# A change to a kernel

A Trainium2 kernel in raw Bass. Each change is traced through the code before it is run; then its result is given, and at the end why.

## The inputs

From the reference program:

~~~python
kernel_name = 'mk_perceiver_d1_seqx_r4_5c6122'
~~~

The reference program's inputs, by name, type and shape:

~~~text
x: float32 [8, 64, 256]
ctx_1024: float32 [8, 1601, 256]
L0_xattn_Wq: float32 [256, 256]
L0_xattn_bq: float32 [256]
L0_xattn_Wk: float32 [256, 256]
L0_xattn_bk: float32 [256]
L0_xattn_Wv: float32 [256, 256]
L0_xattn_bv: float32 [256]
L0_xattn_Wo: float32 [256, 256]
L0_xattn_bo: float32 [256]
L0_attn_key: float32 [4, 512, 256]
L0_attn_value: float32 [4, 512, 256]
L0_attn_in_proj_weight: float32 [768, 256]
L0_attn_out_proj_weight: float32 [256, 256]
L0_ffn_Wg: float32 [256, 8]
L0_ffn_bg: float32 [8]
L0_ffn_W1: float32 [8, 256, 1024]
L0_ffn_b1: float32 [8, 1024]
L0_ffn_W2: float32 [8, 1024, 256]
L0_ffn_b2: float32 [8, 256]
~~~

## The kernel

This version passes the check below. Parts that the changes do not touch are left out, as marked.

~~~python
from contextlib import ExitStack
import concourse.bass as bass
from concourse import mybir
F32 = mybir.dt.float32
F32R = mybir.dt.float32r
BF16 = mybir.dt.bfloat16
ACT = mybir.ActivationFunctionType
ALU = mybir.AluOpType
AX = mybir.AxisListType
P = 128
B, Q, D = 8, 64, 256
S = 1601
H, DK = 16, 16
DC = D // P
HG = P // DK
G = H // HG
PAIRS = HG // 2
TOK = B * Q
TT = TOK // P
KT = -(-S // P)
ROWS = [min(P, S - P * k) for k in range(KT)]
CW = 402
CH = [0, 400, 800, S - CW]
NC = len(CH)
EDGE = [0] + [c + CW for c in CH]
ROW_TILES = 2
RT = P // ROW_TILES
RH = HG // ROW_TILES
E, HID = 8, 1024
HC = HID // P
EPS = 1e-5
SCALE = 0.25
FAR = -1e30
STEPS = 2 * KT
CONST_DMAS, LATE_DMAS = 2, 7
CONSTS_MADE = 3
RING_BANKS = range(2, 7)
LATE_BANKS = range(4, 7)
SUM_PIECES = 4
K_UNITS = G * NC
PIECES = 4
PIECE = DC * HID // PIECES
K_AT = {k: [k] for k in range(K_UNITS)}
V_AT = {3: [0, 1]} | {k: [k - 2] for k in range(4, KT)}
def in_order(counts):
    return {k: range(sum(n for j, n in counts.items() if j < k), sum(n for j, n in counts.items() if j <= k))
            for k in counts}
M_PAIRS = K_UNITS * PAIRS // ROW_TILES
M_AT = in_order({1: 2, 2: 2, 3: 2, 4: 1, 5: 2, 6: 2, 7: 1, 8: 2, 9: 2})
SPLIT_AT = {2: (1, 3), 6: (2, 0), 8: (2, 1), 11: (2, 2)}
FIRST_ORDER = [
# ... lines 52 to 57 left out
    [("M", 8), ("M", 9), ("K", 6), ("V", 3)],
    [("M", 10), ("M", 11), ("K", 7), ("V", 4)],
    [("M", 12), ("M", 13), ("V", 5), ("V", 6), ("M", 14), ("M", 15)],
    [("V", 7), ("V", 8), ("V", 9), ("X", 0), ("X", 1), ("V", 10)],
]
FIRST_STEPS = len(FIRST_ORDER)
FIRST_SPLIT = {1: [(0, 1)], 2: [(0, 2)], 4: [(0, 3)], 9: [(1, 0)]}
FIRST_V_SPLIT_AT = 2
SPLIT_BY_POOL = [(0, 2), (0, 3)]
WARM_UP = (6, 12)
FIRST_TILE_SPLIT = {0: (1, 1), 1: (1, 2)}
REST_STATS_AT = 0
REST_CHAIN = {3: ["p1"], 5: ["r1"], 6: ["p2"], 8: ["r2"], 9: ["p3"], 11: ["r3"]}
SHIFT_AT = KT - 1
FIND_SHIFT_AT = KT - 3
OWN_V = {0: 11, 1: 12}
LAST_V_AT = 1
CHAIN_AT = {3: ["y1"], 5: ["xt1"], 6: ["qk", "v"], 8: ["s0"], 10: ["st00", "st01"], 12: ["s1"], 13: ["st10", "st11"],
            15: ["o0"], 16: ["o1"], 18: ["y2"], 20: ["xt2"], 21: ["router"], 24: ["gt"], 25: ["b2"]}
CHAIN_AT_LAST = {2: ["y1"], 4: ["xt1"], 5: ["qk", "v"], 7: ["s0"], 8: ["st00", "st01"], 10: ["s1"],
                 11: ["st10", "st11"], 12: ["o0", "o1"], 14: ["y2"], 16: ["xt2"], 17: ["router"], 19: ["gt"],
                 20: ["b2"]}
CHAIN_ALONE = {1: ["y1"], 2: ["xt1"], 3: ["qk"], 5: ["s0", "s1", "v"], 6: ["st00", "st01"], 7: ["st10", "st11"],
               8: ["o0", "o1"], 9: ["y2"], 11: ["xt2"], 12: ["router"], 15: ["gt"], 16: ["b2"]}
ALONE_BANKS = [6, 2, 7, 3]
DONE_TILES = TT - 1
FIRST_HIDDEN = {0: [0, 1], 1: [2], 3: [3, 4], 9: [5, 6], 11: [7]}
FIRST_SPLIT_H = {0: [0, 1], 2: [2], 6: [3], 7: [4], 10: [5], 11: [6], 12: [7]}
FIRST_OUTPUT = {1: [0], 2: [1], 8: [2, 3, 4], 11: [5], 12: [6, 7]}
SECOND_HI_AT, SECOND_LO_AT = 4, 7
EXP_FROM, EXP_TO = 5, (7, 12)
LAST_ROWS_AT = 13
SPLIT_W_AT = [5, 6, 7, 8, 9, 10, 11, 12]
def both_tiles(pairs):
    return [("M", ROW_TILES * u + r) for u in pairs for r in range(ROW_TILES)]
READ_BY_ACT = {"p1", "p2", "p3", "v", "V", "VL", "X", "xt1", "qk", "st00", "st01", "st10", "st11", "xt2", "router", "gt"}
class Units:
    def __init__(self, before, batch_after, chain, own=True, after_shift=len(V_AT[SHIFT_AT]), banks=RING_BANKS,
                 late_banks=None):
        chain = chain or {}
        self.chain = chain
        self.after_shift = after_shift
        self.before = before
        self.at = {}
# ... lines 102 to 112 left out
        self.bank = [late_banks[n % len(late_banks)] if late_banks and n >= self.early else banks[n % len(banks)]
                     for n in range(len(order))]
    def counts(self, n):
        a = sum(self.by_act[:n])
        return n, a, n - a
    def bank_of(self, n):
        return self.bank[n]
    def total(self):
        return self.counts(len(self.by_act))
    def wait_filled(self, eng, sem, n):
        eng.wait_ge(sem, self.before[0] + n + 1)
    def wait_read_act(self, eng, by_act, kind):
        n = next(n for s in range(STEPS) for n, k, _ in self.at[s] if k == kind)
        eng.wait_ge(by_act, self.before[1] + self.counts(n + 1)[1])
    def wait_shift(self, eng, by_act, bi):
        if bi == 0:
            eng.wait_ge(by_act, self.before[1] - self.after_shift)
        else:
            n = max(n for s in range(KT) for n, kind, _ in self.at[s] if kind == "X")
            eng.wait_ge(by_act, self.before[1] + self.counts(n + 1)[1])
    def wait_keys(self, eng, by_dve, bi):
        if bi == 0:
            eng.wait_ge(by_dve, self.before[2])
        else:
            n = max(n for s in range(KT) for n, kind, _ in self.at[s] if kind == "K")
            eng.wait_ge(by_dve, self.before[2] + self.counts(n + 1)[2])
    def wait_free(self, eng, by_act, by_dve, n):
        same = [m for m in range(n) if self.bank[m] == self.bank[n]]
        if not same:
            if n == 0 and not (isinstance(self.before[1], int) and self.before[1] == 0):
                eng.wait_ge(by_act, self.before[1])
                eng.wait_ge(by_dve, self.before[2])
            return
        a, d = self.counts(same[-1] + 1)[1:]
        if self.by_act[same[-1]]:
            eng.wait_ge(by_act, self.before[1] + a)
        else:
            eng.wait_ge(by_dve, self.before[2] + d)
    def wait_early(self, eng, by_act, by_dve):
        a, d = self.counts(self.early)[1:]
        eng.wait_ge(by_act, self.before[1] + a)
        eng.wait_ge(by_dve, self.before[2] + d)
def alternate(a, b):
    row = []
    while a or b:
        row += a[:1] + b[:1]
        a, b = a[1:], b[1:]
    return row
def step_units(k, own, following, chain):
    m = both_tiles(M_AT.get(k, [])) if following else []
    if following and k == SHIFT_AT:
        m = [("X", g) for g in range(G)]
    others = [("K", u) for u in K_AT.get(k, [])] if following else []
    others += [(c, 0) for c in chain]
    row = m + others
    ahead = len(m[:ROW_TILES])
    row += [("VL", OWN_V[k])] if own and k in OWN_V else []
    row += [("V", u) for u in V_AT.get(k, [])] if following else []
    return ahead, row
def unit_of_max(u):
    c, rest = divmod(u, G * PAIRS)
    g, rest = divmod(rest, PAIRS)
    i, r = divmod(rest, ROW_TILES)
    width = EDGE[c + 1] - EDGE[c]
    return c, g, r * (PAIRS // ROW_TILES) + i, width + width % 2
def add(a, b, times=1):
    return tuple(x + times * y for x, y in zip(a, b))
def runs():
# ... lines 181 to 183 left out
        row = [u for kind, n in units for u in (both_tiles([n]) if kind == "M" else [(kind, n)])]
        prologue.at[s] = [(len(order) + i, *r) for i, r in enumerate(row)]
        order += [kind for kind, _ in row]
    prologue.by_act = [k in READ_BY_ACT for k in order]
    prologue.bank = [RING_BANKS[n % len(RING_BANKS)] for n in range(len(order))]
    first = Units(prologue.total(), 2, REST_CHAIN, after_shift=1)
    start = add(first.before, first.total())
    middle_total = Units(start, 2, CHAIN_AT).total()
    def middle(t):
        return Units(add(start, middle_total, t - 1), 2, CHAIN_AT)
    last = Units(add(start, middle_total, TT - 2), 1, CHAIN_AT_LAST, late_banks=LATE_BANKS)
    tail = Units(add(last.before, last.total()), 0, CHAIN_ALONE, False, banks=ALONE_BANKS)
    return prologue, first, middle, last, tail
PROLOGUE, FIRST, MIDDLE, LAST, TAIL = runs()
def perceiver_kernel(nc, x, ctx_t, w_t, wg_t, biases, bo_row, bg_row, w1, b1, w2, b2, eye, masks, causal, out):
    stack = ExitStack()
    with stack:
        def sem(name):
            return stack.enter_context(nc.semaphore(name))
        def sb(name, shape, dt=F32, where=stack):
            return where.enter_context(nc.sbuf_tensor(name, shape, dt))
# ... lines 205 to 207 left out
        ones_f = sb("ones_f", [P, P])
# ... lines 209 to 216 left out
        bo_all = sb("bo_all", [1, D])
# ... lines 218 to 221 left out
        x_all = sb("x_all", [P, TT, D])
# ... lines 223 to 225 left out
        w_sb = sb("w_sb", [P, 6, DC, D])
        causal_sb = sb("causal_sb", [P, Q])
        causal_bf = sb("causal_bf", [P, Q], BF16)
        o_t = sb("o_t", [P, G, P])
# ... lines 230 to 253 left out
        earlier = sb("earlier", [P, E, E])
# ... lines 255 to 295 left out
        bank = stack.enter_context(nc.psum_tensor("bank", [P, 8, 512], F32))
        O = 7
# ... lines 298 to 310 left out
        xn_ready = sem("xn_ready")
# ... lines 312 to 325 left out
        read_dve = sem("read_dve")
# ... lines 327 to 345 left out
        tile_done = sem("tile_done")
        w_in = [sem(f"w_in{i}") for i in range(2)]
        w_hi_done = sem("w_hi_done")
        w_split = sem("w_split")
        h_psum = sem("h_psum")
        h_ready = sem("h_ready")
        h_split = sem("h_split")
        y_chunk = sem("y_chunk")
        y_taken = sem("y_taken")
        stored = sem("stored")
        block = stack.enter_context(nc.Block())
        def chunk_of_all(e, c):
            return (e + 1) * HC + c
        def score_bank(b, k):
            return ROW_TILES * (k % 2) if isinstance(b, int) and b == B - 1 else 0
        def is_first(b):
            return isinstance(b, int) and b == 0
        def split_lo(engine, eng, b, c):
            eng.wait_ge(ctx_hi_done, b * NC + c + 1)
            engine.tensor_tensor(ctx_lo[:, :, EDGE[c]:EDGE[c + 1]], ctx_raw[:, c % 2, :, 0:EDGE[c + 1] - EDGE[c]],
                                 ctx_hi[:, :, EDGE[c]:EDGE[c + 1]].bitcast(F32),
                                 ALU.subtract).then_inc(ctx_lo_done, 1)
# ... lines 368 to 381 left out
        def _(sp):
            sp.dma_start(x_all[:, 0:1, :], x[:, 0:1, :]).then_inc(x_in, 16)
            def load(b, c):
                if not (is_first(b) and c < 2):
                    sp.wait_ge(ctx_lo_done, b * NC + c - 1)
                sp.dma_start(ctx_raw[:, c % 2, :, 0:EDGE[c + 1] - EDGE[c]],
                             ctx_t[b, :, :, EDGE[c]:EDGE[c + 1]]).then_inc(ctx_in[c % 2], 16)
            def load_expert(e, i):
                sp.dma_start(raw_sb[i][:, 0], w1[e]).then_inc(w_in[i], 16)
                sp.dma_start(raw_sb[i][:, 1], w2[e]).then_inc(w_in[i], 16)
            sp.dma_start(ident[:, :], eye).then_inc(consts_in, 16)
            sp.dma_start(bias_sb[:, :, :], biases).then_inc(consts_in, 16)
            load(0, 0)
            sp.dma_start(w_raw[:, 0], w_t[:, 6]).then_inc(k_weights_in, 16)
            sp.dma_start(w_sb[:, 0], w_t[:, 0]).then_inc(weights_in, 16)
            load(0, 1)
            sp.dma_start(w_raw[:, 1], w_t[:, 7]).then_inc(v_weights_in, 16)
            for dst, src in ((bo_sb[:, :], bo_row), (bg_sb[:, :], bg_row), (wg_sb[:, :, :], wg_t),
                             (b1_sb[:, :, :], b1), (b2_sb[:, :], b2), (causal_sb[:, :], causal)):
                sp.dma_start(dst, src).then_inc(late_in, 16)
            load(0, 2)
            sp.dma_start(x_all[:, 1:TT, :], x[:, 1:TT, :]).then_inc(rest_in, 16)
            load(0, 3)
            sp.dma_start(w_sb[:, 1:6], w_t[:, 1:6]).then_inc(late_in, 16)
            for c in range(NC):
                load(1, c)
            with sp.Fori(1, TT) as t:
                for bi in range(2):
                    for c in range(NC):
                        load(2 * t + bi, c)
            sp.wait_ge(scores_done, (B - 1) * KT + LAST_V_AT + 2)
            load_expert(0, 0)
            load_expert(1, 1)
            with sp.Fori(1, E // 2) as p:
                for i in range(2):
                    sp.wait_ge(w_split, (2 * p + i - 1) * 2 * PIECES)
                    load_expert(2 * p + i, i)
            sp.wait_ge(y_taken, E)
            sp.dma_start(out, x_all[:, :, :]).then_inc(stored, 16)
            sp.wait_ge(stored, 16)
        @block.gpsimd
        def _(pool):
            nc.gpsimd.memset(zero[:, :], 0.0).then_inc(consts_made, 1)
            nc.gpsimd.memset(neg_half[:, :], -0.5).then_inc(exponent_made, 1)
            nc.gpsimd.memset(ones_bf[:, :], 1.0).then_inc(consts_made, 1)
            nc.gpsimd.memset(ones_f[:, :], 1.0).then_inc(consts_made, 1)
            pool.dma_start(mask_sb[:, :], masks).then_inc(mask_in, 16)
            pool.wait_ge(exponent_made, 1)
            def inverse_root(n, first=0, width=1):
                pool.wait_ge(stats_ready, n)
                at = slice(first, first + width)
                nc.gpsimd.tensor_tensor(rstd[:, at], var_eps[:, at], neg_half[:, at],
                                        ALU.pow).then_inc(rstd_ready, 1)
            inverse_root(1)
            pool.wait_ge(weights_hi_done, 2)
            pool.wait_ge(kv_weights_split, 1)
            nc.gpsimd.tensor_tensor(wv_lo[:, :, :], w_raw[:, 1], wv_hi[:, :, :].bitcast(F32),
                                    ALU.subtract).then_inc(kv_weights_split, 1)
            for b, c in SPLIT_BY_POOL:
                pool.wait_ge(ctx_lo_done, b * NC + c)
                split_lo(nc.gpsimd, pool, b, c)
            pool.wait_ge(consts_made, CONSTS_MADE)
            pool.wait_ge(rstd_ready, 1)
            def tile(t, more, chain):
                for s in range(STEPS):
                    bi, k = divmod(s, KT)
                    b = 2 * t + bi
                    if not more == bi == 1:
                        sum_probabilities(nc.gpsimd, pool, b, k, s, SUM_PIECES)
                    if t == 0 and s == REST_STATS_AT:
                        inverse_root(2, 1, TT - 1)
                    if "y1" in chain.get(s, []):
                        inverse_root(2 * t + 1)
                    if "y2" in chain.get(s, []):
                        inverse_root(2 * t + 2)
            tile(0, 2, {})
            for t in range(1, TT - 1):
                tile(t, 2, CHAIN_AT)
            tile(TT - 1, 1, CHAIN_AT_LAST)
            inverse_root(2 * TT + 1)
            inverse_root(2 * TT + 2)
        @block.scalar
        def _(act):
            def split_hi(b, c):
                act.wait_ge(ctx_in[c % 2], 16 * (2 * b + c // 2 + 1))
                nc.scalar.activation(ctx_hi[:, :, EDGE[c]:EDGE[c + 1]], ctx_raw[:, c % 2, :, 0:EDGE[c + 1] - EDGE[c]],
                                     ACT.Copy).then_inc(ctx_hi_done, 1)
            def queries_hi(src, t):
                for g in range(G):
                    nc.scalar.activation(q_hi[:, 2 * t:2 * t + 2, g, :],
                                         src[:, g * P:g * P + P].rearrange("p (b q) -> p b q", b=2),
                                         ACT.Identity, bias=bias_sb[:, 0, g:g + 1]).then_inc(q_hi_done, 1)
            def unit(units, n, kind, u, t, b, parity):
                if kind[0] == "r" and kind != "router":
                    units.wait_filled(act, filled, n)
                    queries_hi(bank[:, units.bank_of(n), :], int(kind[1]))
                    return
                if kind == "M" or kind in ("y1", "s0", "s1", "o0", "o1", "y2", "b2"):
                    return
                src = bank[:, units.bank_of(n), :]
                units.wait_filled(act, filled, n)
                if kind == "K":
                    c, g = divmod(u, G)
                    nc.scalar.activation(k_hi[parity][:, g, EDGE[c]:EDGE[c + 1]], src[:, EDGE[c] - CH[c]:CW],
                                         ACT.Identity, bias=bias_sb[:, 1, g:g + 1]).then_inc(k_hi_done, 1)
                elif kind in ("V", "VL"):
                    nc.scalar.activation(v_sb[0:ROWS[u], u * D:u * D + D], src[0:ROWS[u], 0:D],
                                         ACT.Copy).then_inc(read_act, 1)
                elif kind == "X":
                    nc.scalar.activation(shift_rows[:, parity, u, :], src, ACT.Copy,
                                         scale=1.0 / RT).then_inc(read_act, 1)
                elif kind == "xt1" or kind[0] == "p":
                    nc.scalar.activation(xn_t[:, :, :].rearrange("p c n -> p (c n)"), src[:, 0:D],
                                         ACT.Copy).then_inc(read_act, 1)
                elif kind == "qk":
                    nc.scalar.activation(k2_t[:, :, :], src[:, G * P:2 * G * P].rearrange("p (g n) -> p g n", g=G),
                                         ACT.Copy)
                    nc.scalar.activation(q2_t[:, :, :], src[:, 0:G * P].rearrange("p (g n) -> p g n", g=G),
                                         ACT.Copy, scale=SCALE).then_inc(read_act, 1)
                elif kind == "v":
                    nc.scalar.activation(v2[:, :], src[:, 0:D], ACT.Copy).then_inc(read_act, 1)
                elif kind.startswith("st"):
                    bi, g = int(kind[2]), int(kind[3])
                    rows = slice(bi * Q, bi * Q + Q)
                    nc.scalar.activation(probs2[rows, g * 512:g * 512 + 512], src[rows, :], ACT.Exp)\
                        .then_inc(read_act, 1)
                elif kind == "xt2":
                    nc.scalar.activation(xn_t[:, :, :].rearrange("p c n -> p (c n)"), src[:, 0:D],
                                         ACT.Copy).then_inc(read_act, 1)
                    act.wait_ge(read_act, units.before[1] + units.counts(n + 1)[1])
                    nc.scalar.activation(xn2_hi[:, :, bass.ds(t * P, P)], xn_t[:, :, :], ACT.Copy)\
                        .then_inc(xn2_hi_done, 1)
                elif kind == "router":
                    act.wait_ge(negmax_ready, t + 1)
                    nc.scalar.activation(logits[:, :], src[:, 0:E], ACT.Exp, bias=row_max[:, :],
                                         accum_out=row_sum[:, :]).then_inc(read_act, 1)
                elif kind == "gt":
                    nc.scalar.activation(gates_t[:, :], src[0:E, 0:P], ACT.Copy).then_inc(read_act, 1)
            def step(units, s, t, b, parity):
                for n, kind, u in units.at[s]:
                    if not (kind == "X" and units is not PROLOGUE):
                        unit(units, n, kind, u, t, b, parity)
            def prepare(k):
                for b, c in FIRST_SPLIT.get(k, []):
                    split_hi(b, c)
                if k == FIRST_V_SPLIT_AT:
                    act.wait_ge(v_weights_in, 16)
                    weights_hi(1, wv_hi)
                step(PROLOGUE, k, 0, 0, 0)
            def weights_hi(w, dst):
                nc.scalar.activation(dst[:, :, :], w_raw[:, w], ACT.Copy).then_inc(weights_hi_done, 1)
# ... lines 533 to 546 left out
            def split_w(i, count, j):
                w, part = divmod(j, PIECES)
                if j == 0:
                    act.wait_ge(w_in[i], count)
                at = slice(part * PIECE, part * PIECE + PIECE)
                nc.scalar.activation(w_hi[i][:, w, at], raw_sb[i][:, w, at], ACT.Copy).then_inc(w_hi_done, 1)
            def gelu(e, c, n, at, width, wait):
                act.wait_ge(h_psum, n + 1)
                if wait:
                    act.wait_ge(h_split, n - 1)
                nc.scalar.activation(h_raw[:, c % 2, 0:width], bank[:, at, 0:width],
                                     ACT.Gelu, bias=b1_sb[:, bass.ds(e, 1), c:c + 1].rearrange("p a b -> p (a b)"))\
                    .then_inc(h_ready, 1)
# ... lines 560 to 586 left out
            def alone(s):
                for m, kind, u in TAIL.at[s]:
                    unit(TAIL, m, kind, u, TT - 1, B, 0)
            def use_table(function):
                nc.scalar.activation(warm[:, :], zero[:, :], function)
# ... lines 592 to 603 left out
            def last_rows():
                for c in range(HC):
                    alone(LAST_ROWS_AT + c)
                    gelu(0, c, chunk_of_all(0, c), c % 3, P, True)
                    if c < PIECES:
                        split_w(1, 32, PIECES + c)
            def experts(p, more):
                for i in range(2):
                    e = 2 * p + i
                    if is_first(e):
                        last_rows()
                        continue
                    for c in range(HC):
                        if is_first(p) and c < 2:
                            alone(LAST_ROWS_AT + HC + c)
                        gelu(e, c, chunk_of_all(e, c), c % 4, TOK, True)
                        if i == 0 or more:
                            if c == PIECES:
                                act.wait_ge(y_chunk, chunk_of_all(e, 0))
                            split_w((i + 1) % 2, 32 * (p + 1 + i), c)
            experts(0, True)
# ... lines 625 to 628 left out
        def _(dve):
            links = [0, 0]
            def link(ins):
                links[0] += 1
                ins.then_inc(dve_step, 1)
                dve.wait_ge(dve_step, links[1] + links[0])
            def statistics(src, at=0):
                link(nc.vector.bn_stats(stats[:, at, :], src))
                nc.vector.memset(unused[:, :], 0.0)
                link(nc.vector.bn_aggr(mean_var[:, at, :], stats[:, at, :]))
            def normalize(dst, src, n, done, at=0):
                dve.wait_ge(rstd_ready, n)
                nc.vector.tensor_scalar(dst, src, mean_var[:, at, 0:1], rstd[:, at:at + 1], ALU.subtract,
                                        ALU.mult).then_inc(done, 1)
            def own_heads(src, read, count):
                both = src.rearrange("p (w s q) -> p w s q", w=2 * G, s=2)
                link(nc.vector.tensor_scalar(odd, both[:, :, 1, :], mask_sb[:, HG + 1:HG + 2], None, ALU.mult))
                nc.vector.scalar_tensor_tensor(out=own, in0=both[:, :, 0, :], scalar=mask_sb[:, HG:HG + 1],
                                               in1=odd, op0=ALU.mult, op1=ALU.add).then_inc(read, 1)
                dve.wait_ge(read, count)
            def divide_heads(dst, done):
                link(nc.vector.reciprocal(own[:, G:2 * G, :], own[:, G:2 * G, :]))
                nc.vector.tensor_tensor(dst, own[:, 0:G, :], own[:, G:2 * G, :], ALU.mult).then_inc(done, 1)
            def on_diagonal(dst, values, done):
                nc.vector.tensor_tensor(dst, ident[:, :].unsqueeze(1).broadcast_to([P, G * PAIRS, P]),
                                        values.unsqueeze(2).broadcast_to([P, G * PAIRS, P]), ALU.mult).then_inc(done, 1)
            def spread_own_queries(bi, dst):
                nc.vector.tensor_tensor(
                    dst[:, :, :, :], q2_t[:, :, bi * Q:bi * Q + Q].unsqueeze(2).broadcast_to([P, G, HG, Q]),
                    mask_sb[:, 0:HG].unsqueeze(1).unsqueeze(3).broadcast_to([P, G, HG, Q]),
                    ALU.mult).then_inc(qbd2_ready, 1)
            def spread_queries(b, parity, which=None):
                mask = row_mask[:, :].unsqueeze(1).unsqueeze(3).broadcast_to([P, G, RH, Q])
                for part, dst, done in ((q_hi, qbd_hi, qbd_hi_ready), (q_lo, qbd_lo, qbd_ready)):
                    if which and dst is not which:
                        continue
                    values = part[:, bass.ds(b, 1)].rearrange("p b g q -> p (b g) q").bitcast(F32)
                    nc.vector.tensor_tensor(dst[:, parity], values.unsqueeze(2).broadcast_to([P, G, RH, Q]),
                                            mask, ALU.mult).then_inc(done, 1)
            def queries_lo(src, t, done):
                dve.wait_ge(q_hi_done, G * t + G)
                for g in range(G):
                    nc.vector.scalar_tensor_tensor(
                        out=q_lo[:, 2 * t:2 * t + 2, g, :], in0=src[:, g * P:g * P + P].rearrange("p (b q) -> p b q", b=2),
                        scalar=bias_sb[:, 0, g:g + 1], in1=q_hi[:, 2 * t:2 * t + 2, g, :].bitcast(F32), op0=ALU.add,
                        op1=ALU.subtract).then_inc(q_split if g < G - 1 else done, 1)
            def unit(units, n, kind, u, t, b, parity):
                src = bank[:, units.bank_of(n), :]
                if kind[0] == "r" and kind != "router":
                    queries_lo(src, int(kind[1]), read_dve)
                    return
                if kind == "K":
                    c, g = divmod(u, G)
                    dve.wait_ge(k_hi_done, b * K_UNITS + u + 1)
                    nc.vector.scalar_tensor_tensor(
                        out=k_lo[parity][:, g, EDGE[c]:EDGE[c + 1]], in0=src[:, EDGE[c] - CH[c]:CW],
                        scalar=bias_sb[:, 1, g:g + 1], in1=k_hi[parity][:, g, EDGE[c]:EDGE[c + 1]].bitcast(F32),
                        op0=ALU.add, op1=ALU.subtract).then_inc(read_dve, 1)
                elif kind == "router":
                    units.wait_filled(dve, filled, n)
                    nc.vector.tensor_reduce(row_max[:, :], src[:, 0:E], AX.X, ALU.max, negate=True)\
                        .then_inc(negmax_ready, 1)
                elif kind == "xt2":
                    dve.wait_ge(xn2_hi_done, t + 1)
                    nc.vector.tensor_tensor(xn2_lo[:, :, bass.ds(t * P, P)], xn_t[:, :, :],
                                            xn2_hi[:, :, bass.ds(t * P, P)].bitcast(F32), ALU.subtract)\
                        .then_inc(xn2_split, 1)
                if kind in READ_BY_ACT or kind == "K":
                    return
                units.wait_filled(dve, filled, n)
                if kind == "M":
                    c, g, j, width = unit_of_max(u)
                    nc.vector.tensor_reduce(maxes[:, g * PAIRS + j, c:c + 1], src[:, 0:width], AX.X,
                                            ALU.max).then_inc(read_dve, 1)
                elif kind in ("y1", "y2"):
                    x_tile = x_all[:, bass.ds(t, 1), :].rearrange("p a n -> p (a n)")
                    nc.vector.tensor_tensor(x1[:, :], src[:, 0:D], x_tile if kind == "y1" else x1[:, :],
                                            ALU.add).then_inc(read_dve, 1)
                elif kind in ("s0", "s1"):
                    nc.vector.tensor_tensor(masked[:, :, :], src.rearrange("p (n k) -> p n k", k=Q),
                                            causal_sb[:, :].unsqueeze(1).broadcast_to([P, G * PAIRS, Q]),
                                            ALU.add).then_inc(read_dve, 1)
                elif kind in ("o0", "o1"):
                    bi = int(kind[1])
                    own_heads(src, read_dve, units.before[2] + units.counts(n + 1)[2])
                    divide_heads(o2_t[:, :, bi * Q:bi * Q + Q], o2_ready)
                elif kind == "b2":
                    x_tile = x_all[:, bass.ds(t, 1), :].rearrange("p a n -> p (a n)")
                    nc.vector.tensor_tensor(x_tile, x1[:, :], src[:, 0:D], ALU.add).then_inc(read_dve, 1)
                    nc.vector.memset(unused[:, :], 0.0).then_inc(tile_done, 1)
            def after_units(units, s, *kinds):
                for n, kind, _ in units.at[s]:
                    if kinds and kind not in kinds:
                        continue
                    if kind in ("y1", "y2", "s0", "s1"):
                        dve.wait_ge(read_dve, units.before[2] + units.counts(n + 1)[2])
                    if kind in ("y1", "y2"):
                        statistics(x1[:, :])
                        nc.vector.tensor_scalar(var_eps[:, 0:1], mean_var[:, 0, 1:2], EPS, None,
                                                ALU.add).then_inc(stats_ready, 1)
                    elif kind in ("s0", "s1"):
                        link(nc.vector.tensor_reduce(neg_max2[:, :], masked[:, :, :], AX.X, ALU.max, negate=True))
# ... lines 731 to 747 left out
            def chain_between(units, s, t):
# ... lines 749 to 761 left out
                if "router" in before:
                    route(units, t)
            def variances(first, last):
                for t in range(first, last):
                    statistics(x_all[:, t, :], t)
                nc.vector.tensor_scalar(var_eps[:, first:last], mean_var[:, first:last, 1], EPS, None,
                                        ALU.add).then_inc(stats_ready, 1)
            dve.wait_ge(x_in, 16)
            variances(0, 1)
            normalize(xn[:, :], x_all[:, 0, :], 1, xn_ready)
            def find_shift():
                link(nc.vector.tensor_reduce(neg_max[:, :], maxes[:, :, :], AX.X, ALU.max, negate=True))
                on_diagonal(shift[:, :, :], neg_max[:, :], shift_ready)
            def prepare(k):
                if k == FIRST_STEPS - 1:
                    dve.wait_ge(read_dve, PROLOGUE.total()[2])
                    find_shift()
                    queries_lo(bank[:, 1, :], 0, q_split)
                    dve.wait_ge(q_split, G)
                    spread_queries(0, 0, qbd_lo)
                for b, c in FIRST_SPLIT.get(k, []):
                    if (b, c) not in SPLIT_BY_POOL:
                        split_lo(nc.vector, dve, b, c)
                for n, kind, u in PROLOGUE.at[k]:
                    unit(PROLOGUE, n, kind, u, 0, 0, 0)
# ... lines 787 to 805 left out
            def split_w(i, n, j):
                w, part = divmod(j, PIECES)
                at = slice(part * PIECE, part * PIECE + PIECE)
                dve.wait_ge(w_hi_done, n + 1)
                nc.vector.tensor_tensor(w_lo[i][:, w, at], raw_sb[i][:, w, at], w_hi[i][:, w, at].bitcast(F32),
                                        ALU.subtract).then_inc(w_split, 1)
            last_rest = max(n for s in range(KT) for n, kind, _ in FIRST.at[s] if kind[0] == "r")
            rest_queries_read = FIRST.before[2] + FIRST.counts(last_rest + 1)[2]
            def tile(t, units, more, chain):
                for s in range(STEPS):
# ... lines 816 to 819 left out
                    if k == 0 and more > bi:
                        if not is_first(b):
                            dve.wait_ge(scores_done, b * KT)
                            dve.wait_ge(q_split, G + TT - 1)
                            dve.wait_ge(read_dve, rest_queries_read)
                        spread_queries(b + 1, (bi + 1) % 2)
                    if k == 1 and not is_first(b):
# ... lines 827 to 829 left out
                    if k == FIND_SHIFT_AT and more > bi:
                        n = max(n for j in range(s) for n, kind, _ in units.at[j] if kind == "M")
                        dve.wait_ge(read_dve, units.before[2] + units.counts(n + 1)[2])
                        find_shift()
                    for m, kind, u in units.at[s]:
# ... lines 835 to 862 left out
            divide_heads(o_t[:, :, Q:2 * Q], o_ready)
            def gated_sum(e, first, last, at):
                for t in range(first, last):
                    ins = nc.vector.scalar_tensor_tensor(
                        out=x_all[:, t, :], in0=bank[:, at + t // 2, (t % 2) * D:(t % 2) * D + D],
                        scalar=gates[:, t, bass.ds(e, 1)], in1=x_all[:, t, :], op0=ALU.mult, op1=ALU.add)
                ins.then_inc(y_taken, 1)
            def split_h(c, n, width, wait):
                dve.wait_ge(h_ready, n + 1)
                if wait:
                    dve.wait_ge(y_chunk, n - 3)
                link(nc.vector.tensor_copy(h_hi[:, c % 4, 0:width], h_raw[:, c % 2, 0:width]))
                nc.vector.tensor_tensor(h_lo[:, c % 4, 0:width], h_raw[:, c % 2, 0:width],
                                        h_hi[:, c % 4, 0:width].bitcast(F32), ALU.subtract).then_inc(h_split, 1)
            def alone(s):
                for m, kind, u in TAIL.at[s]:
                    unit(TAIL, m, kind, u, TT - 1, B, 0)
                    if kind == "s0":
                        after_units(TAIL, s, "s0")
                after_units(TAIL, s, "y1", "y2", "s1")
                chain_between(TAIL, s, TT - 1)
# ... lines 884 to 890 left out
            def last_rows():
                for c in range(HC):
                    alone(LAST_ROWS_AT + c)
                    split_h(c, chunk_of_all(0, c), P, True)
                    if c < PIECES:
                        split_w(1, 3 * PIECES + c, PIECES + c)
            def experts(p, more):
                for i in range(2):
                    e = 2 * p + i
                    if is_first(e):
                        last_rows()
                        continue
                    for c in range(HC):
                        if is_first(p) and c < 2:
                            alone(LAST_ROWS_AT + HC + c)
                        split_h(c, chunk_of_all(e, c), TOK, True)
                        if i == 0 or more:
                            split_w((i + 1) % 2, (e + 1) * 2 * PIECES + c, c)
                        if c == 2:
                            dve.wait_ge(y_chunk, chunk_of_all(e, 0))
                            gated_sum(e - 1, 0, TT, 4 + 2 * ((i + 1) % 2))
            experts(0, True)
            start = links[0]
            per = 2 * HC
            with dve.Fori(1, E // 2 - 1) as p:
                links[0] = start
                links[1] = (p - 1) * per
                experts(p, True)
            links[:] = [start + (E // 2 - 2) * per, 0]
            experts(E // 2 - 1, False)
            dve.wait_ge(y_chunk, chunk_of_all(E, 0))
            gated_sum(E - 1, 0, TT, 6)
        @block.tensor
        def _(pe):
            def split_product(dst, pairs, start=True, stop=True, **more):
                n = 0
                for (a_hi, a_lo), (b_hi, b_lo) in pairs:
                    for lhs, rhs in ((a_hi, b_hi), (a_hi, b_lo), (a_lo, b_hi)):
                        n += 1
                        last = nc.tensor.matmul(dst, lhs, rhs, start=(start and n == 1),
                                                stop=(stop and n == 3 * len(pairs)), **more)
                return last
            def weigh_heads(dst_bank, at, lhs, p_rows, start, stop, place):
                for g in range(G):
                    for j in range(PAIRS):
                        m = place(g, j)
                        ins = nc.tensor.matmul(dst_bank[32 * j:32 * j + 32, (at + g) * P:(at + g + 1) * P], lhs(g, j),
                                               p_rows[:, m * P:(m + 1) * P],
                                               start=(start and g == 0), stop=stop, skip_group_check=True)
                return ins
            def by_group(g, j):
                return g * PAIRS + j
            def by_row_tile(g, j):
                r, i = divmod(j, PAIRS // ROW_TILES)
                return (r * G + g) * (PAIRS // ROW_TILES) + i
            def transposes(dst):
                for c in range(DC):
                    ins = nc.tensor.transpose(dst[:, c * P:c * P + P], xn[:, c * P:c * P + P], ident[:, :])
                return ins
            def own_queries_of(dst):
                for g in range(G):
                    for c in range(DC):
                        ins = nc.tensor.matmul(dst[:, g * P:g * P + P], w_sb[:, 0, c, g * P:g * P + P], xn_t[:, c, :],
                                               start=(c == 0), stop=(c == DC - 1))
                return ins
            def unit(units, n, kind, u, t, b, parity):
                dst = bank[:, units.bank_of(n), :]
                units.wait_free(pe, read_act, read_dve, n)
                if kind == "K":
                    c, g = divmod(u, G)
# ... lines 961 to 979 left out
                elif kind == "M":
# ... lines 981 to 984 left out
                        pe.wait_ge(qbd_hi_ready, b + 1)
                    rows = slice(RT * r, RT * r + RT)
                    ins = nc.tensor.matmul(dst[:, 0:width],
                                           qbd_hi[rows, parity, g, 2 * i:2 * i + 2, :].rearrange("p s q -> p (s q)"),
                                           k_hi[parity][rows, g, EDGE[c + 1] - width:EDGE[c + 1]],
                                           start=True, stop=True)
                elif kind == "y1":
                    pe.wait_ge(o_ready, 2 * t + 2)
                    for g in range(G):
                        nc.tensor.matmul(dst[:, 0:D], o_t[:, g, :], w_sb[:, 1, g, :], start=(g == 0), stop=False)
                    ins = nc.tensor.matmul(dst[:, 0:D], ones_f[0:1, :], bo_all[:, :], start=False, stop=True)
                elif kind[0] == "p":
                    pe.wait_ge(xn_ready, int(kind[1]) + 1)
                    ins = transposes(dst)
                elif kind[0] == "r" and kind != "router":
                    units.wait_read_act(pe, read_act, f"p{kind[1]}")
                    ins = own_queries_of(dst)
                elif kind == "xt1":
                    pe.wait_ge(xn1_ready, t + 1)
                    ins = transposes(dst)
# ... lines 1005 to 1068 left out
            def scores(units, b, bi, k):
                n = b * KT + k
                rows = ROWS[k]
                if units is LAST and bi == 1 and k >= 1:
                    if k == 1:
                        units.wait_early(pe, read_act, read_dve)
                    pe.wait_ge(exp_done, n - 1)
                elif not (is_first(b) and k == 0):
                    pe.wait_ge(exp_done, n)
                if k == 0:
                    pe.wait_ge(qbd_ready, b + 1)
                    units.wait_shift(pe, read_act, bi)
                    units.wait_keys(pe, read_dve, bi)
                keys = slice(k * P, k * P + rows)
                for g in range(G):
# ... lines 1084 to 1095 left out
            def weigh(b, bi, k):
                n = b * KT + k
                buf = (KT * bi + k) % 2
                pe.wait_ge(exp_done, n + 1)
                if k == 0 and not is_first(b):
                    pe.wait_ge(o_read, b)
                rows = slice(0, ROWS[k])
                weigh_heads(bank[:, O, :], 0, lambda g, j: v_sb[rows, k * D + g * P + 32 * j:k * D + g * P + 32 * j + 32],
                            probs[rows, buf, :], k == 0, k == KT - 1, by_row_tile).then_inc(pv_done, 1)
            def denominators(b):
                pe.wait_ge(summed, (b + 1) * KT)
                weigh_heads(bank[:, O, :], G, lambda g, j: ones_f[:, 0:32], prob_sum[:, :], False, True,
                            by_row_tile).then_inc(denom_done, 1)
            def prepare(k):
                for n, kind, u in PROLOGUE.at[k]:
                    unit(PROLOGUE, n, kind, u, 0, 0, 0)
            def warm_up(count):
                for _ in range(count):
                    nc.tensor.matmul(bank[:, O, :], ones_bf[:, :], ones_bf[:, :].unsqueeze(1).broadcast_to([P, 4, P]),
                                     start=True, stop=True)
            pe.wait_ge(consts_made, CONSTS_MADE)
            warm_up(WARM_UP[0])
            pe.wait_ge(consts_in, CONST_DMAS * 16)
            pe.wait_ge(xn_ready, 1)
            transposes(bank[:, 0, :]).then_inc(xt_psum, 1)
            warm_up(WARM_UP[1])
# ... lines 1122 to 1154 left out
            tile(TT - 1, LAST)
            weigh(B - 1, 1, KT - 1)
            denominators(B - 1)
            def hidden(i, c, at, first, last):
                w = [part[i][:, 0, :].rearrange("p (d n) -> p d n", d=DC) for part in (w_hi, w_lo)]
                cols, toks = slice(c * P, c * P + P), slice(first * P, last * P)
                split_product(bank[:, at, 0:(last - first) * P],
                              [((w[0][:, d, cols], w[1][:, d, cols]), (xn2_hi[:, d, toks], xn2_lo[:, d, toks]))
                               for d in range(DC)]).then_inc(h_psum, 1)
            def output(i, c, n, at, first, last):
                pe.wait_ge(h_split, n + 1)
                cols = slice(c * D, c * D + D)
                for t in range(first, last):
                    toks = slice((t - first) * P, (t - first) * P + P)
                    ins = split_product(bank[:, at + t // 2, (t % 2) * D:(t % 2) * D + D],
                                        [((h_hi[:, c % 4, toks], h_lo[:, c % 4, toks]),
                                          (w_hi[i][:, 1, cols], w_lo[i][:, 1, cols]))],
                                        start=(c == 0 and (t % 2 == 0 or t == first)), stop=(c == HC - 1), skip_group_check=True)
                ins.then_inc(y_chunk, 1)
            def alone(s):
                for n, kind, u in TAIL.at[s]:
                    unit(TAIL, n, kind, u, TT - 1, B, 0)
            for s in range(LAST_ROWS_AT):
                alone(s)
                for c in FIRST_HIDDEN.get(s, []):
                    if c == 0:
                        pe.wait_ge(w_split, PIECES)
                        pe.wait_ge(xn2_split, DONE_TILES)
# ... lines 1183 to 1189 left out
            def last_rows():
                pe.wait_ge(xn2_split, TT)
                for c in range(HC):
                    n = chunk_of_all(0, c)
                    alone(LAST_ROWS_AT + c)
                    pe.wait_ge(h_ready, n - 1 if c < 2 else n - 2)
                    hidden(0, c, c % 3, DONE_TILES, TT)
                    if c >= 2:
                        output(0, c - 2, n - 2, 4, DONE_TILES, TT)
            def experts(p):
                for i in range(2):
                    e = 2 * p + i
                    if is_first(e):
                        last_rows()
                        continue
                    second = is_first(p)
                    for c in range(HC):
                        n = chunk_of_all(e, c)
                        if c == 0:
                            pe.wait_ge(w_split, e * 2 * PIECES + PIECES)
                        if c == 2 and second:
                            pe.wait_ge(tile_done, TT)
                        if second and c < 2:
                            alone(LAST_ROWS_AT + HC + c)
                        pe.wait_ge(h_ready, n - 1 if second and c < 2 else n - 3)
                        hidden(i, c, c % 4, 0, TT)
                        if c >= 2:
                            if c == 2:
                                pe.wait_ge(w_split, e * 2 * PIECES + 2 * PIECES)
                            if c == 2 and not second:
                                pe.wait_ge(y_taken, e - 1)
                            output(i, c - 2, n - 2, 4 + 2 * i, 0, TT)
                        else:
                            output((i + 1) % 2, HC + c - 2, n - 2, 4 + 2 * ((i + 1) % 2),
                                   DONE_TILES if second else 0, TT)
            experts(0)
            with pe.Fori(1, E // 2) as p:
                experts(p)
            for c in (HC - 2, HC - 1):
                output(1, c, chunk_of_all(E - 1, c), 6, 0, TT)
def kernel(**a):
    import numpy as np
    import concourse.bacc as bacc
    from concourse.bass_utils import run_bass_kernel_spmd
    def t(w):
        w = np.asarray(w)
        return w.T.reshape(DC, P, -1).transpose(1, 0, 2)
    f = {k: np.asarray(v) for k, v in a.items()}
    wi = f["L0_attn_in_proj_weight"]
    ctx = f["ctx_1024"].transpose(0, 2, 1).reshape(B, DC, P, S).transpose(0, 2, 1, 3)
    weights = np.stack([t(f["L0_xattn_Wq"]), t(f["L0_xattn_Wo"]), t(wi[0:D]), t(wi[D:2 * D]), t(wi[2 * D:3 * D]),
                        t(f["L0_attn_out_proj_weight"]), t(f["L0_xattn_Wk"]), t(f["L0_xattn_Wv"])], 1)
    biases = np.stack([f["L0_xattn_" + n].reshape(DC, P).T for n in ("bq", "bk", "bv")], 1)
    row = np.arange(P)
    head = (row[:, None] // DK == np.arange(HG)[None]).astype(np.float32)
    parity = (row[:, None] // DK % 2 == np.arange(2)[None]).astype(np.float32)
    hidden = np.where(np.arange(Q)[None] > (row % Q)[:, None], np.float32(FAR), np.float32(0))
    arrays = {
        "x": f["x"].reshape(TT, P, D).transpose(1, 0, 2),
        "ctx_t": ctx, "w_t": weights, "wg_t": t(f["L0_ffn_Wg"].T), "biases": biases,
        "bo_row": f["L0_xattn_bo"][None], "bg_row": f["L0_ffn_bg"][None],
        "w1": f["L0_ffn_W1"].reshape(E, DC, P, HID).transpose(0, 2, 1, 3),
        "b1": f["L0_ffn_b1"].reshape(E, HC, P).transpose(2, 0, 1),
        "w2": f["L0_ffn_W2"].reshape(E, HC, P, D).transpose(0, 2, 1, 3),
        "b2": f["L0_ffn_b2"],
        "eye": np.eye(P, dtype=np.float32), "masks": np.concatenate([head, parity], 1), "causal": hidden,
    }
    nc = bacc.Bacc("TRN2", target_bir_lowering=False, num_devices=1)
    args, feeds = [], {}
    for name, v in arrays.items():
        v = np.ascontiguousarray(v)
        feeds["in_" + name] = v
        args.append(nc.dram_tensor("in_" + name, v.shape, mybir.dt.from_np(v.dtype), kind="ExternalInput").ap())
    out = nc.dram_tensor("result", (P, TT, D), F32, kind="ExternalOutput").ap()
    perceiver_kernel(nc, *args, out)
    r = run_bass_kernel_spmd(nc, [feeds], core_ids=[0])
    return r.results[0]["result"].transpose(1, 0, 2).reshape(B, Q, D)
~~~

## The check

Each version is built for the chip and then run in the instruction-level simulator with its race detector on. The run must end, and the outputs must be finite and agree with the reference within bounds. A version can fail by a data race, a semaphore race, a deadlock, NaN or inf, wrong values, a read of memory that it has not written, or a refusal by the build. The simulator fills memory that was never written with NaN and refuses most reads of bytes that still belong to an earlier tile.

## Change 1, to the kernel above

~~~diff
--- before.py
+++ after.py
@@ -64,10 +64,10 @@
 FIRST_SPLIT = {1: [(0, 1)], 2: [(0, 2)], 4: [(0, 3)], 9: [(1, 0)]}
 FIRST_V_SPLIT_AT = 2
 SPLIT_BY_POOL = [(0, 2), (0, 3)]
-WARM_UP = (6, 12)
+WARM_UP = (6, 8)
 FIRST_TILE_SPLIT = {0: (1, 1), 1: (1, 2)}
 REST_STATS_AT = 0
-REST_CHAIN = {3: ["p1"], 5: ["r1"], 6: ["p2"], 8: ["r2"], 9: ["p3"], 11: ["r3"]}
+REST_CHAIN = {3: ["p1"], 5: ["r1"], 6: ["p2"], 8: ["r2"], 9: ["p3"], 11: ["r3"], 13: ["bias"]}
 SHIFT_AT = KT - 1
 FIND_SHIFT_AT = KT - 3
 OWN_V = {0: 11, 1: 12}
@@ -352,6 +352,7 @@
         h_split = sem("h_split")
         y_chunk = sem("y_chunk")
         y_taken = sem("y_taken")
+        y_bank = sem("y_bank")
         stored = sem("stored")
         block = stack.enter_context(nc.Block())
         def chunk_of_all(e, c):
@@ -416,9 +417,10 @@
                 for i in range(2):
                     sp.wait_ge(w_split, (2 * p + i - 1) * 2 * PIECES)
                     load_expert(2 * p + i, i)
-            sp.wait_ge(y_taken, E)
-            sp.dma_start(out, x_all[:, :, :]).then_inc(stored, 16)
-            sp.wait_ge(stored, 16)
+            for t in range(TT):
+                sp.wait_ge(y_taken, E + t)
+                sp.dma_start(out[:, t:t + 1, :], x_all[:, t:t + 1, :]).then_inc(stored, 16)
+            sp.wait_ge(stored, 16 * TT)
         @block.gpsimd
         def _(pool):
             nc.gpsimd.memset(zero[:, :], 0.0).then_inc(consts_made, 1)
@@ -476,7 +478,7 @@
                     units.wait_filled(act, filled, n)
                     queries_hi(bank[:, units.bank_of(n), :], int(kind[1]))
                     return
-                if kind == "M" or kind in ("y1", "s0", "s1", "o0", "o1", "y2", "b2"):
+                if kind in ("M", "bias", "y1", "s0", "s1", "o0", "o1", "y2", "b2"):
                     return
                 src = bank[:, units.bank_of(n), :]
                 units.wait_filled(act, filled, n)
@@ -672,6 +674,8 @@
                         out=q_lo[:, 2 * t:2 * t + 2, g, :], in0=src[:, g * P:g * P + P].rearrange("p (b q) -> p b q", b=2),
                         scalar=bias_sb[:, 0, g:g + 1], in1=q_hi[:, 2 * t:2 * t + 2, g, :].bitcast(F32), op0=ALU.add,
                         op1=ALU.subtract).then_inc(q_split if g < G - 1 else done, 1)
+            bias_added = FIRST.before[2] + FIRST.counts(1 + next(n for s in range(STEPS) for n, kind, _ in FIRST.at[s]
+                                                                 if kind == "bias"))[2]
             def unit(units, n, kind, u, t, b, parity):
                 src = bank[:, units.bank_of(n), :]
                 if kind[0] == "r" and kind != "router":
@@ -700,7 +704,14 @@
                     c, g, j, width = unit_of_max(u)
                     nc.vector.tensor_reduce(maxes[:, g * PAIRS + j, c:c + 1], src[:, 0:width], AX.X,
                                             ALU.max).then_inc(read_dve, 1)
+                elif kind == "bias":
+                    dve.wait_ge(xn_ready, TT)
+                    nc.vector.tensor_tensor(x_all[:, :, :], x_all[:, :, :],
+                                            src[:, 0:D].unsqueeze(1).broadcast_to([P, TT, D]), ALU.add)\
+                        .then_inc(read_dve, 1)
                 elif kind in ("y1", "y2"):
+                    if kind == "y1":
+                        dve.wait_ge(read_dve, bias_added)
                     x_tile = x_all[:, bass.ds(t, 1), :].rearrange("p a n -> p (a n)")
                     nc.vector.tensor_tensor(x1[:, :], src[:, 0:D], x_tile if kind == "y1" else x1[:, :],
                                             ALU.add).then_inc(read_dve, 1)
@@ -918,8 +929,9 @@
                 experts(p, True)
             links[:] = [start + (E // 2 - 2) * per, 0]
             experts(E // 2 - 1, False)
-            dve.wait_ge(y_chunk, chunk_of_all(E, 0))
-            gated_sum(E - 1, 0, TT, 6)
+            for t in range(TT):
+                dve.wait_ge(y_bank, t // 2 + 1)
+                gated_sum(E - 1, t, t + 1, 6)
         @block.tensor
         def _(pe):
             def split_product(dst, pairs, start=True, stop=True, **more):
@@ -991,8 +1003,10 @@
                 elif kind == "y1":
                     pe.wait_ge(o_ready, 2 * t + 2)
                     for g in range(G):
-                        nc.tensor.matmul(dst[:, 0:D], o_t[:, g, :], w_sb[:, 1, g, :], start=(g == 0), stop=False)
-                    ins = nc.tensor.matmul(dst[:, 0:D], ones_f[0:1, :], bo_all[:, :], start=False, stop=True)
+                        ins = nc.tensor.matmul(dst[:, 0:D], o_t[:, g, :], w_sb[:, 1, g, :], start=(g == 0),
+                                               stop=(g == G - 1))
+                elif kind == "bias":
+                    ins = nc.tensor.matmul(dst[:, 0:D], ones_f[0:1, :], bo_all[:, :], start=True, stop=True)
                 elif kind[0] == "p":
                     pe.wait_ge(xn_ready, int(kind[1]) + 1)
                     ins = transposes(dst)
@@ -1161,7 +1175,7 @@
                 split_product(bank[:, at, 0:(last - first) * P],
                               [((w[0][:, d, cols], w[1][:, d, cols]), (xn2_hi[:, d, toks], xn2_lo[:, d, toks]))
                                for d in range(DC)]).then_inc(h_psum, 1)
-            def output(i, c, n, at, first, last):
+            def output(i, c, n, at, first, last, by_bank=False):
                 pe.wait_ge(h_split, n + 1)
                 cols = slice(c * D, c * D + D)
                 for t in range(first, last):
@@ -1170,7 +1184,10 @@
                                         [((h_hi[:, c % 4, toks], h_lo[:, c % 4, toks]),
                                           (w_hi[i][:, 1, cols], w_lo[i][:, 1, cols]))],
                                         start=(c == 0 and (t % 2 == 0 or t == first)), stop=(c == HC - 1), skip_group_check=True)
-                ins.then_inc(y_chunk, 1)
+                    if by_bank and t % 2:
+                        ins.then_inc(y_bank, 1)
+                if not by_bank:
+                    ins.then_inc(y_chunk, 1)
             def alone(s):
                 for n, kind, u in TAIL.at[s]:
                     unit(TAIL, n, kind, u, TT - 1, B, 0)
@@ -1226,7 +1243,7 @@
             with pe.Fori(1, E // 2) as p:
                 experts(p)
             for c in (HC - 2, HC - 1):
-                output(1, c, chunk_of_all(E - 1, c), 6, 0, TT)
+                output(1, c, chunk_of_all(E - 1, c), 6, 0, TT, c == HC - 1)
 def kernel(**a):
     import numpy as np
     import concourse.bacc as bacc
~~~

### Trace

1. The hunks, in order.
 - `WARM_UP` goes from (6, 12) to (6, 8): fewer dummy matmuls into bank 7.
 - `REST_CHAIN` gains `13: ["bias"]`: one more unit in `FIRST`, a ring bank, one more `filled` and one more `read_dve`.
 - A semaphore `y_bank` is added.
 - sync: one store becomes four, with waits `y_taken >= E + t` and `stored >= 16 * TT`.
 - scalar: "bias" joins the kinds skipped.
 - vector: constant `bias_added`; a "bias" branch adds a PSUM row into all of `x_all`; y1 waits on `bias_added`.
 - vector end: four `gated_sum` calls, each behind `y_bank`.
 - tensor: y1 loses the `bo_all` matmul; "bias" gains it.
 - tensor: `output` takes `by_bank`, used for the last chunk only.

2. Warm-up. `warm_up` writes `bank[:, O, :]` with `start=True` and increments nothing. Four fewer such matmuls change no count. `weigh` begins bank 7 with `start` at k == 0. This is timing only.

3. Unit bookkeeping for "bias". KT = 13, so step 13 is bi = 1, k = 0. `step_units` places chain kinds after the K unit and before `VL`. "bias" is not in `READ_BY_ACT`, so `counts` gives it to the DVE, and the new branch does `.then_inc(read_dve, 1)`: exactly one. `start = add(first.before, first.total())` carries the extra one into every later threshold. `__init__` is partly left out, but other chain kinds enter through the same table.

4. Does an engine mis-parse the kind? ACT tests `kind[0] == "r"`, then returns for "bias" before `wait_filled`. The DVE passes the K, router and xt2 tests, is not stopped by `READ_BY_ACT`, waits filled, and enters its branch. The tensor branch sets `ins` before the `p` and `r` tests. The `filled` increment itself lies in a left-out part of `unit`; it must serve all kinds through `ins`.

5. Could `wait_shift` be upset? For the next tile it waits `before[1] - after_shift`, counting ACT reads only, after the X units of step 25. The new unit is a DVE one at step 13, so ACT counts are unchanged. `wait_keys` uses `before[2]`, the total, which now includes bias; the DVE reaches it. No stall.

6. The bank. `FIRST` cycles banks 2 to 6, so later units shift by one slot; `wait_free` recomputes from `self.bank`, and each new Units object waits for both totals at n = 0. Scores sit in 0 and 1 (`score_bank` gives 0 or 2 only for b = 7) and O is 7. No overlap.

7. Matmul legality: `ones_f[0:1, :]` by `bo_all` [1, 256] gives 128 x 256 with every row equal to `bo_all`, `start=True, stop=True`. These are the operands of the removed matmul. In y1, G = 2: g = 0 starts, g = 1 stops, and `ins` now holds that second matmul.

8. Is `bo_all` written by then? Formerly its first read was y1 of tile 0, in the middle tile's step 3, behind `o_ready >= 2`. Now it is read at step 13 of tile 0, with only `wait_free` printed ahead. Its writer lies in left-out lines of the prologue or of `tile`. `bo_row` and `w_t[:, 1:6]` are loads issued early on the sync queue, ahead of `load(1, c)`, so the sources do not depend on later progress; but whether tensor waits for the writer before step 13 is not printed. This remains open and cannot support a fault.

9. The x_all addition. Writers before it: the loads, seen by the DVE through `variances`. Readers before it: `bn_stats`, closed by `link`; `normalize` for tiles 0 to 3, each incrementing `xn_ready`. The branch waits `xn_ready >= TT` = 4, which is after the last normalize completes. Could that wait block the DVE on itself? p3 is at step 9 and r3 at 11, and tensor's p3 waits `xn_ready >= 4`, so the normalize precedes step 13 in DVE order. No deadlock.

10. Operands: one PSUM input, broadcast [P, 4, 256], and one SBUF input, in place over identical addresses. The Trainium skill states that a VectorE instruction may take one tensor input from PSUM; this has one.

11. Readers after it. y1 reads `x_tile` behind `dve.wait_ge(read_dve, bias_added)`, `FIRST.before[2]` plus DVE reads up to and including bias, all integers. No chain with y1 runs in `FIRST`. b2 overwrites `x_tile` only after y1. Sum: (x + bo) + attention, equal up to rounding to the former. Each tile receives bo once, since the addition covers all four tiles once.

12. `y_taken`. Expert calls at c == 2 for e = 1..7 give gated_sum(0..6), seven increments. The final four raise it to 8, 9, 10, 11. Sync waits 8, 9, 10, 11 for t = 0..3, so each store follows its own tile's sum. The stores and later sums touch different t slices. `stored` reaches 64 only when all four have fully landed. Tensor waits at most `y_taken >= 6`, unaffected.

13. `y_bank`. The last `output` has c = 7: t = 0, 1 write bank 6, t = 2, 3 bank 7; increments come after t = 1 and t = 3. DVE waits 1, 1, 2, 2. Is bank 6 still being written at value 1? The Trainium skill says matmuls complete in program order, so the t = 1 increment covers t = 0 and all c = 6 work there. While DVE reads bank 6, tensor writes bank 7, a different bank.

14. `y_chunk` loses its last increment. Its former reader at chunk_of_all(E, 0) = 72 is the removed wait. Remaining: `split_h` at e = 7, c = 7 waits 71 - 3 = 68; `gated_sum(6)` waits 64; ACT's split wait stops at e = 6, since `more` is false. Nothing waits for 72.

15. DVE neighbours at the end: the four sums read `x_all` slices last written by gated_sum(6) in e = 7's c == 2, with `link` waits of chunks 3 to 7 between. No fresh read-after-write remains.

16. Weighing. Counts, banks, order and arithmetic close in the printed lines. The riskiest new access is the earlier read of `bo_all` at step 13, whose writer is not printed; if it were unordered, a data race or unwritten read would come first. For `x_all`, `dve.wait_ge(xn_ready, TT)` and the `bias_added` wait close it. The forecast is a pass, with that residue.

Verdict before the run: it passes the check (chance of passing: 73 in 100).

### Result

The version passed the check. It also gave the right result on a Trainium2 chip.

## Why change 1 passed

A near version failed with a data race:

~~~text
PsumBankConflict: PSUM bank conflict (core 0): DVE READ(bank) and the earlier PE WRITE(bank) both use PSUM bank 6, partitions 0-31, and nothing orders them: the earlier instruction is PE instruction #5415 and engine DVE is only synchronized with PE instructions through #5412.
Prior Instruction I-10096 :  PE Matmult out=[dt.float32@bank_set+3328:[[4096, 128], [1, 256]]] in=[dt.float32r@w_hi_1_set+3840:[[4096, 128], [1, 256]], dt.float32r@h_lo_set+1664:[[2048, 128], [1, 128]]] start_tensor_calc=False stop_tensor_calc=True tile_size=(128, 128) tile_position=(0, 0)  update:S[y_tile]++1
[cut]
~~~

From that version to this one:

~~~diff
--- before.py
+++ after.py
@@ -353,5 +353,5 @@
         y_chunk = sem("y_chunk")
         y_taken = sem("y_taken")
-        y_tile = sem("y_tile")
+        y_bank = sem("y_bank")
         stored = sem("stored")
         block = stack.enter_context(nc.Block())
@@ -931,5 +931,5 @@
             experts(E // 2 - 1, False)
             for t in range(TT):
-                dve.wait_ge(y_tile, t + 1)
+                dve.wait_ge(y_bank, t // 2 + 1)
                 gated_sum(E - 1, t, t + 1, 6)
         @block.tensor
@@ -1176,5 +1176,5 @@
                               [((w[0][:, d, cols], w[1][:, d, cols]), (xn2_hi[:, d, toks], xn2_lo[:, d, toks]))
                                for d in range(DC)]).then_inc(h_psum, 1)
-            def output(i, c, n, at, first, last, by_tile=False):
+            def output(i, c, n, at, first, last, by_bank=False):
                 pe.wait_ge(h_split, n + 1)
                 cols = slice(c * D, c * D + D)
@@ -1185,7 +1185,7 @@
                                           (w_hi[i][:, 1, cols], w_lo[i][:, 1, cols]))],
                                         start=(c == 0 and (t % 2 == 0 or t == first)), stop=(c == HC - 1), skip_group_check=True)
-                    if by_tile:
-                        ins.then_inc(y_tile, 1)
-                if not by_tile:
+                    if by_bank and t % 2:
+                        ins.then_inc(y_bank, 1)
+                if not by_bank:
                     ins.then_inc(y_chunk, 1)
             def alone(s):
~~~

The version holds at the final sums, the place where it could most easily have broken. Bank 6 holds output tiles 0 and 1, bank 7 tiles 2 and 3: `bank[:, at + t // 2, ...]` with `at` = 6. The line `if by_bank and t % 2:` increments `y_bank` only after the second tile of a bank, and `dve.wait_ge(y_bank, t // 2 + 1)` waits 1, 1, 2, 2. DVE therefore reads bank 6 only after the last write to it.

The near version incremented `y_tile` after every tile and waited `t + 1`. At value 1, DVE could read tile 0 while PE still wrote tile 1 in the same bank. The message fits: `bank_set+3328` is 6 × 512 + 256, tile 1's half of bank 6, and `h_lo_set+1664` is 3 × 512 + 128, chunk 7's slot at tile 1. The ids #5412 and #5415 are three apart, one `split_product` of three matmuls. The DVE read fits tile 0's `gated_sum`, the one that waits only for tile 0's last matmul, which #5412 would be; the part of the message shown prints no operands for that read.

The deciding rule comes from the message, and the Trainium skill's page on PSUM agrees: engines are kept apart by bank and quadrant, not by address, and a chip raises a collision error. The near version on a chip: not run.

The trace in hindsight. The forecast was right. Step 13 decided it: one increment per bank, waits 1, 1, 2, 2, and bank 6 finished before DVE reads it. The counts come out the same on recount: `y_taken` at 8 to 11, `stored` at 64, 72 for `chunk_of_all(E, 0)`, 68 for the last `split_h` wait.

Steps 3, 4 and 9 lean on left-out lines: how `__init__` files the new kind, where `filled` is incremented, and which lines run `normalize` for tiles 1 to 3. Step 8 left the writer of `bo_all` open. The clean run with the race detector settles these for this program: the read at step 13 was of written bytes and ordered.

To carry over. When one completion signal is split so that a PSUM reader starts earlier, check that each signal follows the last matmul into the whole bank, not only into the columns about to be read.
